# A change to a kernel

A Trainium2 kernel in raw Bass. Each change is traced through the code before it is run; then its result is given, and at the end why.

## The inputs

From the reference program:

~~~python
kernel_name = 'mk_gnn_ffn_d2_gnn_r16_f707b8'
~~~

The reference program's inputs, by name, type and shape:

~~~text
x: float32 [3125, 256]
src: int32 [100000]
dst: int32 [100000]
edge_attr_64: float32 [100000, 64]
L0_gnn_W1: float32 [320, 512]
L0_gnn_b1: float32 [512]
L0_gnn_W2: float32 [512, 256]
L0_gnn_b2: float32 [256]
L0_ffn_gate_w: float32 [256, 16]
L0_ffn_gate_b: float32 [16]
L0_ffn_w1: float32 [16, 256, 512]
L0_ffn_w2: float32 [16, 256, 512]
L0_ffn_w3: float32 [16, 512, 256]
L1_gnn_W: float32 [256, 256]
L1_gnn_b: float32 [256]
L1_ffn_attention_mask: float32 [8, 1, 1, 256]
L1_ffn_wr: float32 [256, 1]
L1_ffn_br: float32 [1]
L1_ffn_w1: float32 [256, 1024]
L1_ffn_b1: float32 [1024]
L1_ffn_w2: float32 [1024, 256]
L1_ffn_b2: float32 [256]
~~~

## The kernel

This version passes the check below. Parts that the changes do not touch are left out, as marked.

~~~python
from contextlib import ExitStack
import concourse.bass as bass
from concourse import mybir
ALU = mybir.AluOpType
ACT = mybir.ActivationFunctionType
AX = mybir.AxisListType
F32 = mybir.dt.float32
BF16 = mybir.dt.bfloat16
F16 = mybir.dt.float16
I32 = mybir.dt.int32
U32 = mybir.dt.uint32
N = 3125
NT = 25
D = 256
NE = 100000
E0 = 782
EL = NE - 127 * E0
EC = 784
CH = 782
SL = 1848
SLP = 1920
NSB = SLP // 128
NB8 = SL // 8
KT = 44
KR = 126
GE = 1024
NG = 98
NQ = NG + NT - 1
LASTROW = (NE - GE) // 8
PADS = NG * GE - NE
RA = 8
G_ALL = 24
DB = 6
NX = 16
HID = 512
NS = 64
SC = 1024
PADNODE = 4095
YS = 1024.0
KEEP = 1561
NR = 13
LNEPS = 1e-5
NW = 3
LANE0 = (0, 22, 43)
RG = 4
NAB = 8
AB0 = 2
NEV = 4
OHR = 8
ABANK = (5, 7, 1)
SUM_AT, SQ_AT, XT_AT, PART_AT = 4, 20, 41, 47
NCS = EC // 8
OHS = ((0, 9), (9, 18), (18, NT))
G0 = 4
HB = 28600
SHIFTS = (27, 23, 19, 15, 11, 7, 3, 0)
GROUPS = [list(range(a, min(a + 4, NT))) for a in range(0, NT, 4)]
COMB = [list(range(a, min(a + 2, NT))) for a in range(0, NT, 2)]
NSY = 3
NYV = 8
GROUPS3 = [list(range(a, min(a + 4, NR))) for a in range(0, NR, 4)]
NGR = len(GROUPS)
PASSES = [list(range(0, 10)), list(range(10, 19)), list(range(19, 25))]
PAIRS = [[p[i:i + 2] for i in range(0, len(p), 2)] for p in PASSES]
ALL_PAIRS = [pr for p in PAIRS for pr in p]
NP_ = len(ALL_PAIRS)
TBANK = [7] * 10 + [7, 0, 1]
OBANK = [3] * 5 + [6] * 5 + [6, 2, 7]
RS1 = 1
RS2 = RS1 + NGR
RS3 = RS2 + len(COMB)
(V_CST, V_DF, V_NM0, V_IDX, V_YIDX, V_SHIFT0, V_COLS, V_M, V_SLOT, V_SLOT1, V_SLOT2, V_EI, V_IDS, V_DEG, V_DINV, V_TWO, V_RID,
 V_GID, V_SID) = range(1, 20)
P_STA, P_CNT, P_ROW, P_POS, P_CW, P_IDS, P_TWO, P_RID = range(1, 9)
A_CNT, A_EXP, A_CW, A_DEG = range(1, 5)
class Cut:
    def __init__(self, arena, at=0):
        self.arena, self.at = arena, at
    def __call__(self, shape, dt=F32):
        n = 1
        for s in shape:
            n *= s
        words = n if dt not in (BF16, F16) else (n + 1) // 2
        assert self.at + words <= HB, (self.at, words)
        v = self.arena[:, self.at:self.at + words]
        self.at += words
        if dt in (BF16, F16):
            v = v.bitcast(dt)[:, 0:n]
        elif dt != F32:
            v = v.bitcast(dt)
        if len(shape) == 2:
            v = v.rearrange("p (a b) -> p a b", b=shape[1])
        elif len(shape) == 3:
            v = v.rearrange("p (a b c) -> p a b c", b=shape[1], c=shape[2])
        return v
class Lane:
    def __init__(self, e):
        self.e, self.got, self.n, self.at = e, {}, {}, None
    def wait_ge(self, sem, val):
        if val > self.got.get(sem.name, 0):
            self.e.wait_ge(sem, val)
            self.got[sem.name] = val
    def done(self, ins, sem):
        ins.then_inc(sem, 1)
        self.n[sem.name] = self.n.get(sem.name, 0) + 1
        self.at = (sem, self.n[sem.name])
        return self.at
    def hold(self):
        if self.at:
            self.wait_ge(*self.at)
def bc(ap, axis, n):
    v = ap.unsqueeze(axis)
    shape = list(v.shape)
    shape[axis] = n
    return v.broadcast_to(shape)
def row(v):
    return v.rearrange("(a n) -> a n", a=1)
def lane_slot(i):
    return LANE0[i % NW] + i // NW
def accumulator(n, i):
    if n == 0:
        return i // 2, i % 2
    if n == 1:
        return (5 + i // 2, i % 2) if i < 4 else ((i - 4) // 2, i % 2)
    return 3 + i // 2, i % 2
def y_rows(k):
    return min(KR * (k + 1), NT * 128)
def part_slot(h):
    return PART_AT + 4 * h // 3
def before_slot(i, q):
    return G0 + ((NB8 - G0) * (4 * i + q)) // (4 * NS)
def program(nc, x, src, dst, attr, gW1, gb1, gW2, gb2, gate_w, gate_b, ew1, ew2, ew3,
            cW, cb, amask, wr, br, fw1, fb1, fw2, fb2, out):
    ctx = ExitStack()
    with ctx:
        def sb(name, shape, dt=F32):
            return ctx.enter_context(nc.sbuf_tensor(name, shape, dt))
        def sem(name):
            return ctx.enter_context(nc.semaphore(name))
        def sems(name, n):
            return [sem(f"{name}{i}") for i in range(n)]
        PS = [ctx.enter_context(nc.psum_tensor(f"ps{i}", [128, 512], F32)) for i in range(8)]
        X = sb("X", [128, NT, D])
        XB = sb("XB", [128, NT, D])
# ... lines 145 to 163 left out
        cbr = sb("cbr", [128, D])
        wrr = sb("wrr", [128, D])
        brr = sb("brr", [128, 1])
        fb1c = sb("fb1c", [128, 8])
        fb2r = sb("fb2r", [128, D])
        CB = sb("CB", [128, SLP], BF16)
        BB = sb("BB", [128, SLP], BF16)
# ... lines 171 to 209 left out
        tab = sb("tab", [128, 8, 15], I32)
        late = sb("late", [128, NR])
        slo = sb("slo", [128, EC], BF16)
        shi = sb("shi", [128, EC], BF16)
# ... lines 214 to 218 left out
        xt_d = nc.dram_tensor("xt_scr", [NT * 128, D], F32).ap()
        y2_d = nc.dram_tensor("y2_scr", [NT * 256, D], F32).ap()
        a_d = nc.dram_tensor("a_scr", [SL * 75 * 128], F16).ap()
        xh_d = nc.dram_tensor("xh_scr", [NT * 128, D], F32).ap()
        x3_d = nc.dram_tensor("x3_scr", [NT * 128, D], F32).ap()
        y_d = nc.dram_tensor("y_scr", [NT * 128, 512], F16).ap()
        dc_d = nc.dram_tensor("dc_scr", [CH * 128], I32).ap()
        sc_d = nc.dram_tensor("sc_scr", [CH * 128], I32).ap()
        cnt_d = nc.dram_tensor("cnt_scr", [SLP], F32).ap()
# ... lines 228 to 257 left out
        TOP = HB - 3 * SLP
# ... lines 259 to 270 left out
        CT = ca([2, 512])
# ... lines 272 to 275 left out
        HT = ca([2, 4, 512])
# ... lines 277 to 279 left out
        def part_of(g, c):
            n = 128 * len(GROUPS[g])
            if c < 2:
                return part[:, 1024 * g + n * c:1024 * g + n * c + n]
            return XB[:, GROUPS[g][0]:GROUPS[g][-1] + 1, :].rearrange("p t d -> p (t d)")[:, n * (c - 2):n * (c - 1)]
        ca = Cut(arena, mlp_end)
        idb = ca([NT, 2], BF16)
        M = ca([NX, NT, 2], BF16)
# ... lines 288 to 333 left out
        cz = ca([2, D])
        jk = ca([D])
        wsum = ca([NT])
        wm = ca([NT])
        ca = Cut(arena)
        XT3 = ca([2, 2, 512])
        HT3 = ca([8, 512])
        xg = ca([NR, D])
        ohr = ca([8, 128, 4], BF16)
        x3g = ca([NR, D])
        yz = ca([2, D])
        cmp3 = ca([15, NT], BF16)
# ... lines 346 to 358 left out
        pl = ca([NT], I32)
        hi1 = ca([NT, NR], BF16)
        rid = ca([NT, 2 * NR], BF16)
        ids = ca([NR])
        gid = ca([NR], U32)
        sid = ca([NR], U32)
        wg = ca([NR])
        p3 = pos3.rearrange("p a b -> p (a b)")
        assert ca.at <= KT * 256 + NT * 256
# ... lines 368 to 375 left out
        ld_e1, ld_e2, ld_e3 = sems("ld_e1_", NW), sems("ld_e2_", NW), sems("ld_e3_", NW)
        ld_xs = sems("ld_xs", 4)
        st_ys = sems("st_ys", 4)
        ld_g = sems("ld_g", RG)
        ld_ab = sems("ld_ab", NAB)
        st_x3, st_out, st_fin = sem("st_x3"), sem("st_out"), sem("st_fin")
        ld_xg = sems("ld_xg", len(GROUPS3))
        g_iota = sem("g_iota")
        (a_part, a_seg, a_cry, a_sum, a_sq, a_rs, a_xh0, a_xt, a_ct, a_ht, a_xh1, a_xt1, a_once, a_cols, a_xT, a_silu, a_adj,
# ... lines 385 to 393 left out
        (p_once, p_drel, p_seg, p_part, p_deg, p_xt, p_tp, p_hid, p_out, p_gt, p_gm, p_xT, p_h1, p_h2, p_y,
         p_cols, p_adj, p_k, p_t3, p_conv, p_tot, p_xt3, p_h3, p_y3) = (sem("p_" + n) for n in (
            "once", "drel", "seg", "part", "deg", "xt", "tp", "hid", "out", "gt", "gm", "xT", "h1", "h2", "y",
            "cols", "adj", "k", "t3", "conv", "tot", "xt3", "h3", "y3"))
        def sync_program(eng):
# ... lines 399 to 410 left out
            for k in range(NQ):
# ... lines 412 to 449 left out
                if k == 30:
                    eng.dma_start(cbr[:, :], row(cb).broadcast_to([128, D])).then_inc(ld_w1, 16)
                    eng.dma_start(wrr[:, :], wr.rearrange("d o -> o d").broadcast_to([128, D])).then_inc(ld_w1, 16)
                if k == 32:
                    eng.dma_start(brr[:, :], br.rearrange("(a n) -> a n", a=1).broadcast_to([128, 1])).then_inc(ld_w1, 16)
                    eng.dma_start(fb1c[:, :], fb1.rearrange("(c p) -> p c", p=128), allow_slow_non_contiguous=True).then_inc(ld_w1, 16)
                    eng.dma_start(fb2r[:, :], row(fb2).broadcast_to([128, D])).then_inc(ld_w1, 16)
# ... lines 457 to 490 left out
            def adjacency_out(m):
                n = min(16, SL - 16 * m)
                e.wait_ge(a_adj, 4 * m + n // 4)
                eng.dma_start(a_d[m * 16 * 75 * 128:(m * 16 + n) * 75 * 128].rearrange("(s p b) -> p s b", p=75, b=128),
                              ev[0:75, m % NEV, 0:n, :]).then_inc(st_A[m % NEV], 16)
# ... lines 496 to 512 left out
            for i in range(NS + 1):
                while i < NS and 2 * (m + 1) <= before_slot(i, 0):
                    adjacency_out(m)
                    m += 1
                if i and i - 1 + NW < NS:
                    expert_weights(i - 1 + NW)
                if i == NS - 2:
# ... lines 520 to 537 left out
            def y_out(g):
                a, b = COMB[g][0], COMB[g][-1] + 1
                if g >= NSY:
                    e.wait_ge(st_y[g % NSY], 16 * (g // NSY))
                e.wait_ge(v_yl, b)
                eng.dma_start(y_d[a * 128:b * 128, :].rearrange("(t p) d -> p t d", p=128), yhl[:, a:b, :]).then_inc(st_y[g % NSY], 16)
# ... lines 544 to 557 left out
            e.wait_ge(st_out, 16 * (NP_ + 2))
            e.wait_ge(st_fin, 16 * NR)
        def pool_program(eng):
            e = Lane(eng)
            def iota(ap, pattern, sem_, base=0, cm=0):
                eng.iota(ap, pattern=pattern, base=base, channel_multiplier=cm,
                         allow_small_or_imprecise_dtypes=True).then_inc(sem_, 1)
# ... lines 565 to 585 left out
            iota(tab[:, 7, :], [[1, 15]], g_iota, base=1)
            iota(late[:, :], [[128, NR]], g_iota, cm=1)
            eng.memset(onesb[:, :], 1.0).then_inc(g_iota, 1)
            e.wait_ge(v_once, V_IDX)
            e.wait_ge(st_dc, 96)
            for into, frm in ((Dg, dc_d), (Sg, sc_d)):
                for k in range(NSB):
                    e.wait_ge(p_seg, 30 + 3 * (k + NSB * (into is Sg)))
                    eng.indirect_dma_start(into[:, k, :], None, frm.rearrange("(i c) -> i c", c=128),
                                           bass.IndirectOffsetOnAxis(ap=cidx[:, k:k + 1], axis=0)).then_inc(ld_DS, 16)
            def tokens(i):
                m = lane_slot(i)
                e.wait_ge(v_once, V_IDS)
                e.wait_ge(st_xt, 16 * NGR)
                e.wait_ge(p_xT, i - 3)
                eng.indirect_dma_start(xsb[:, i % 4, :], None, xt_d,
                                       bass.IndirectOffsetOnAxis(ap=tok_in[:, m:m + 1], axis=0)).then_inc(ld_xs[i % 4], 16)
            for i in range(4):
                tokens(i)
            for i in range(NS):
                if i + 4 < NS:
                    tokens(i + 4)
                m = lane_slot(i)
                e.wait_ge(v_yb, i + 1)
                eng.indirect_dma_start(
                    y2_d, bass.IndirectOffsetOnAxis(ap=tok_out[:, m:m + 1], axis=0), yb[:, i % 4, :], None,
                    bounds_check=NT * 256 - 1, oob_is_err=False).then_inc(st_ys[i % 4], 16)
            for k in range(KT):
                for g in range((y_rows(k) - 1) // 256 + 1):
                    e.wait_ge(st_y[g % NSY], 16 * (g // NSY + 1))
                e.wait_ge(p_k, k - NYV + 1)
                for i in range(NEV):
                    e.wait_ge(st_A[i], 16 * len(range(i, (SL + 15) // 16, NEV)))
                eng.indirect_dma_start(yv[0:KR, k, :], None, y_d[0:y_rows(k), :],
                                       bass.IndirectOffsetOnAxis(ap=yidx[0:KR, k:k + 1], axis=0)).then_inc(ld_yv[k % NYV], 16)
            def results(g):
                a, b = g[0], g[-1] + 1
                e.wait_ge(v_res, b)
                eng.dma_start(xh_d[a * 128:b * 128, :].rearrange("(t p) d -> p t d", p=128), XB[:, a:b, :]).then_inc(st_x3, 16)
                eng.dma_start(x3_d[a * 128:b * 128, :].rearrange("(t p) d -> p t d", p=128), X[:, a:b, :]).then_inc(st_x3, 16)
                f = min(b, NT - 1)
                if a < f:
                    eng.dma_start(out[a * 128:f * 128, :].rearrange("(t p) d -> p t d", p=128), X[:, a:f, :]).then_inc(st_out, 16)
                if b == NT:
                    for i, j in ((0, 48), (48, N - (NT - 1) * 128)):
                        eng.dma_start(out[(NT - 1) * 128 + i:(NT - 1) * 128 + j, :], X[i:j, NT - 1, :]).then_inc(st_out, 16)
            for pr in ALL_PAIRS:
                results(pr)
            def pull(r, into, frm, sem_):
                e.wait_ge(v_once, V_GID)
                e.wait_ge(st_x3, 16 * 2 * NP_)
                e.wait_ge(p_k, KT * len(PASSES))
                eng.indirect_dma_start(into[:, r, :], None, frm,
                                       bass.IndirectOffsetOnAxis(ap=gid[:, r:r + 1], axis=0)).then_inc(sem_, 16)
            for r in range(NR):
                pull(r, xg, xh_d, ld_xg[r // 4])
            for r in range(NR):
                e.wait_ge(p_h3, 2 * r + 1)
                pull(r, x3g, x3_d, ld_xg[r // 4])
            for r in range(NR):
                e.wait_ge(v_y, r + 1)
                e.wait_ge(v_once, V_SID)
                e.wait_ge(st_out, 16 * (NP_ + 2))
                eng.indirect_dma_start(
                    out, bass.IndirectOffsetOnAxis(ap=sid[:, r:r + 1], axis=0), x3g[:, r, :], None,
                    bounds_check=N - 1, oob_is_err=False).then_inc(st_fin, 16)
        def scalar_program(eng):
            e = Lane(eng)
            eng.dma_start(X[:, 0:NT - 1, :], x[0:(NT - 1) * 128, :].rearrange("(t p) d -> p t d", p=128)).then_inc(ld_x, 16)
            e.wait_ge(v_pad, 3)
            for a, b in ((0, 48), (48, N - (NT - 1) * 128)):
                eng.dma_start(X[a:b, NT - 1, :], x[(NT - 1) * 128 + a:(NT - 1) * 128 + b, :]).then_inc(ld_x, 16)
            def normalize(t, sem_):
                eng.activation(XB[:, t, :], X[:, t, :], ACT.Identity, bias=nm[:, t:t + 1],
                               scale=rs[:, t:t + 1]).then_inc(sem_, 1)
            def x_turned(t):
                e.wait_ge(p_xt, t + 1)
                eng.activation(XB[:, t, :], PS[7][:, 0:256], ACT.Identity).then_inc(a_xt, 1)
            def parts_out(*units):
                for u in units:
                    e.wait_ge(p_part, units[-1] + 1)
                    e.wait_ge(a_xt, GROUPS[u // 4][-1] + 1)
                    eng.activation(part_of(u // 4, u % 4), PS[u % 4][:, 0:128 * len(GROUPS[u // 4])], ACT.Identity).then_inc(a_part, 1)
            e.wait_ge(v_goff, 2)
            for m in range(NQ):
                if m == 13:
                    e.wait_ge(p_once, P_CNT)
                    for q in range(4):
                        ins = eng.activation(counts[0:1, 480 * q:480 * q + 480], PS[q][0:1, 0:480], ACT.Identity)
                    ins.then_inc(a_once, 1)
                if XT_AT + 1 <= m < XT_AT + 1 + NT:
                    x_turned(m - XT_AT - 1)
                for u in range(4 * NGR):
                    if m == part_slot(2 * u + 1) + 1 and u % 4 != 2:
                        parts_out(*((u,) if u % 4 < 2 else (u - 1, u)))
                window = eng.value_load(hqi[0:1, m:m + 1], min_val=0, max_val=NT - 1)
                e.wait_ge(p_seg, m + 1)
                if m + 1 < NQ:
                    eng.activation(carry[:, m % 2, :], PS[4 + m % 3][:, 0:65], ACT.Identity,
                                   scale=keep[:, m + 1:m + 2]).then_inc(a_cry, 1)
                e.wait_ge(a_seg, m)
                eng.activation(agg[:, bass.ds(window, 1), :].rearrange("p a b -> p (a b)"), PS[4 + m % 3][:, 0:65],
                               ACT.Identity).then_inc(a_seg, 1)
                for t in range(2 * (m - SUM_AT), min(2 * (m - SUM_AT) + 2, NT)):
                    if t >= 0:
                        e.wait_ge(ld_x, 48)
                        eng.activation(XB[:, t, :], X[:, t, :], ACT.Identity, scale=1.0 / D,
                                       accum_out=mv[:, t, 0:1]).then_inc(a_sum, 1)
                for t in range(2 * (m - SQ_AT), min(2 * (m - SQ_AT) + 2, NT)):
                    if t >= 0:
                        e.wait_ge(v_once, V_NM0)
                        e.wait_ge(a_sum, t + 1)
                        eng.activation(XB[:, t, :], X[:, t, :], ACT.Square, bias=nm[:, t:t + 1],
                                       accum_out=mv[:, t, 1:2]).then_inc(a_sq, 1)
                if m == SQ_AT + 13:
                    e.wait_ge(a_sq, NT)
                    eng.activation(rs[:, :], mv[:, :, 1], ACT.Sqrt, bias=epsc[:, 0:1], scale=1.0 / D).then_inc(a_rs, 1)
                if XT_AT - 1 <= m < XT_AT - 1 + NT:
                    e.wait_ge(v_once, V_SHIFT0)
                    normalize(m - XT_AT + 1, a_xh0)
            def turned(gi):
                if gi < NGR:
                    n = 128 * len(GROUPS[gi])
                    e.wait_ge(p_tp, gi + 1)
                    e.wait_ge(p_hid, 4 * (gi - 1))
                    e.wait_ge(v_agg, gi + 1)
                    eng.activation(CT[0:64, gi % 2, 0:n], PS[7][0:64, 0:n], ACT.Identity).then_inc(a_ct, 1)
            def gate_in(gi, c):
                if 0 <= gi < NGR:
                    n = 128 * len(GROUPS[gi])
                    e.wait_ge(p_gt, 2 * gi + c + 1)
                    if gi:
                        e.wait_ge(p_gm, GROUPS[gi][0])
                    eng.activation(XT1[:, c, 0:n], PS[c][:, 0:n], ACT.Identity).then_inc(a_xt1, 1)
            def relu(gi, c):
                if gi < NGR:
                    n = 128 * len(GROUPS[gi])
                    e.wait_ge(v_hp, 4 * gi + c + 1)
                    eng.activation(HT[:, gi % 2, c, 0:n], HT[:, gi % 2, c, 0:n], ACT.Relu,
                                   bias=b1g[:, c:c + 1]).then_inc(a_ht, 1)
# ... lines 726 to 748 left out
            for h in range(2):
                to = (CB, BB)[h]
                for q in range(4):
                    n = min(512, SLP - 512 * q)
                    e.wait_ge(p_cols, 4 * h + q + 1)
                    eng.activation(to[:, 512 * q:512 * q + n], PS[4 + q % 2][:, 0:n], ACT.Identity).then_inc(a_cols, 1)
            e.wait_ge(p_once, P_CW)
            eng.activation(cWT[:, :, :], PS[7][:, :].rearrange("p (a b) -> p a b", b=256), ACT.Identity).then_inc(a_once, 1)
            def tokens_turned(i):
                e.wait_ge(p_xT, i + 1)
                e.wait_ge(p_h2, i - 1)
                eng.activation(xT[:, i % 2, :], PS[4][:, 0:256], ACT.Identity).then_inc(a_xT, 1)
            def adjacency(first, end):
                for h in range(2 * first, 2 * end):
                    m = h // 4
                    e.wait_ge(p_adj, h + 1)
                    if m >= NEV:
                        e.wait_ge(st_A[m % NEV], 16 * (m // NEV))
                    eng.activation(ev[0:75, m % NEV, 4 * (h % 4):4 * (h % 4) + 4, :],
                                   PS[ABANK[h % 3]][0:75, :].rearrange("p (s b) -> p s b", b=128),
                                   ACT.Identity).then_inc(a_adj, 1)
# ... lines 770 to 780 left out
            eng.activation(dinv[:, :], dinv[:, :], ACT.Sqrt).then_inc(a_once, 1)
            for gi, g in enumerate(COMB):
                a, b = g[0], g[-1] + 1
                e.wait_ge(v_ag2, b)
# ... lines 785 to 787 left out
                for t in g:
# ... lines 789 to 791 left out
                    e.wait_ge(p_h2, NS)
                    eng.activation(yhl[:, t, 0:256], XB[:, t, :], ACT.Identity, scale=YS).then_inc(a_yh, 1)
            for q, pr in enumerate(ALL_PAIRS):
                a, b, n = pr[0], pr[-1] + 1, 128 * len(pr)
                for t in pr:
                    e.wait_ge(v_ev, t + 1)
                    eng.activation(XB[:, t, :], XB[:, t, :], ACT.Identity, scale=dinv[:, t:t + 1]).then_inc(a_scl, 1)
                e.wait_ge(p_t3, q + 1)
                if q > 1:
# ... lines 801 to 807 left out
                for t in pr:
                    normalize(t, a_xh3)
            def selected_turned(gi):
                n = 128 * len(GROUPS3[gi])
                for c in range(2):
                    e.wait_ge(p_xt3, 2 * gi + c + 1)
                    e.wait_ge(p_h3, 8 * (gi - 1))
                    e.wait_ge(p_k, KT * len(PASSES))
                    eng.activation(XT3[:, gi % 2, c, 0:n], PS[c][:, 0:n], ACT.Identity).then_inc(a_xt3, 1)
            selected_turned(0)
            for gi, g in enumerate(GROUPS3):
                n = 128 * len(g)
                for c in range(8):
                    e.wait_ge(p_h3, 8 * gi + c + 1)
                    if gi:
                        e.wait_ge(p_y3, GROUPS3[gi - 1][-1] + 1)
                    eng.activation(HT3[:, c, 0:n], PS[3 + c % 2][:, 0:n], ACT.Gelu_apprx_tanh,
                                   bias=fb1c[:, c:c + 1]).then_inc(a_h3, 1)
                if gi + 1 < len(GROUPS3):
                    selected_turned(gi + 1)
        def vector_program(eng):
            e = Lane(eng)
            def own(ins):
                e.done(ins, v_own)
            def stats(t, sem_):
                e.hold()
                own(eng.bn_stats(st6[:, t, :], X[:, t, :]))
                e.hold()
                e.done(eng.bn_aggr(mv[:, t, :], st6[:, t, :]), sem_)
            def shift(a, b, sem_):
                e.hold()
                own(eng.reciprocal(rs[:, a:b], rs[:, a:b]))
                e.hold()
                e.done(eng.scalar_tensor_tensor(nm[:, a:b], mv[:, a:b, 0], -1.0, rs[:, a:b], ALU.mult, ALU.mult), sem_)
# ... lines 842 to 867 left out
            e.hold()
            e.done(eng.tensor_scalar(goff, tmp, 128.0, float(LASTROW), ALU.mult, ALU.min), v_goff)
            own(eng.tensor_scalar(sel[0:NG, :], tmp[0:NG, :], iop[0:NG, 0:1], None, ALU.is_equal))
            e.done(eng.tensor_copy(Df[0:NG, :], Di[0:NG, :]), v_once)
# ... lines 872 to 882 left out
            def chunks_begun(k):
                e.wait_ge(g_iota, 6)
                e.wait_ge(p_seg, k // 5)
                e.done(eng.tensor_scalar(flags[0:NG, k % 5, :], io16j[0:NG, :], cst[0:NG, k:k + 1], None, ALU.is_ge), v_cmp)
            for k in range(3):
                chunks_begun(k)
            def columns_one():
                e.wait_ge(g_iota, G_ALL)
                e.wait_ge(ld_cnt, 32)
                own(eng.tensor_tensor(us1[:, :], cnt128[:, :], ioj[:, :], ALU.subtract))
                own(eng.tensor_scalar(sp2, spread[:, :], 0.0, None, ALU.is_ge))
                e.hold()
                own(eng.scalar_tensor_tensor(spread[:, :], spread[:, :], 2.0, sp2, ALU.is_le, ALU.mult))
                own(eng.tensor_scalar(n75[:, :], us1[:, :], 75.0, -75.0, ALU.mult, ALU.add))
                e.done(eng.tensor_scalar(cidx[:, :], cnt128[:, :], -1.0, None, ALU.add), v_once)
            def rows_of_y():
                e.wait_ge(p_once, P_ROW)
                own(eng.scalar_tensor_tensor(nod[0:KR, :], PS[2][0:KR, 0:KT], -3.0, nod[0:KR, :], ALU.mult, ALU.add))
                e.hold()
                e.done(eng.tensor_scalar(yidx[0:KR, :], nod[0:KR, :], float(NT * 128 - 1), None, ALU.min), v_once)
            def sources():
                e.wait_ge(ld_src, 48)
                own(eng.tensor_scalar(s1, srci, 7, None, ALU.logical_shift_right))
                own(eng.tensor_scalar(s2, srci, 127, None, ALU.bitwise_and))
                e.hold()
                own(eng.tensor_copy(slo[:, :], s2))
                own(eng.tensor_copy(shi[:, :], s1))
            def rest_one(k):
                s, a = k % DB, k % RA
                e.wait_ge(ld_ring[k % RA], 16 * (k // RA + 1))
                e.wait_ge(ld_ring[(k + 1) % RA], 16 * ((k + 1) // RA + 1))
                e.wait_ge(p_seg, k - DB + 2)
                e.done(eng.tensor_tensor(r1f[:, s:s + 2, :, :], ringf[:, a:a + 2, :, :], ringb[:, a:a + 2, :, :, 1],
                                         ALU.subtract), v_r1)
# ... lines 917 to 962 left out
            def both_parts(gi, c):
                if gi < NGR:
                    n = 128 * len(GROUPS[gi])
                    e.wait_ge(p_hid, 4 * gi + c + 1)
                    e.wait_ge(a_part, 4 * gi + c + 1)
                    if gi > 1:
                        e.wait_ge(p_out, GROUPS[gi - 2][-1] + 1)
                    e.done(eng.tensor_tensor(HT[:, gi % 2, c, 0:n], PS[3 + c % 2][:, 0:n], part_of(gi, c), ALU.add), v_hp)
# ... lines 971 to 1062 left out
            e.hold()
            own(eng.tensor_scalar(ei[:, :], io64f[:, :], float(NX - 1), None, ALU.min))
            e.hold()
            own(eng.tensor_tensor(newx[:, 1:NS], ei[:, 1:NS], ei[:, 0:NS - 1], ALU.not_equal))
# ... lines 1067 to 1083 left out
            def onehots(g):
                e.wait_ge(a_cols, 8)
                e.wait_ge(p_adj, 2 * (g - OHR + 1))
                o = 4 * (g % OHR)
                cols = [c[:, 8 * g:8 * g + 8].rearrange("p (g r) -> p g r", r=2) for c in (CB, BB)]
                own(eng.tensor_tensor(ohc[:, o:o + 4, :, :], bc(iob2[:, 0:75, :], 1, 4), bc(cols[0], 2, 75), ALU.is_equal))
                e.done(eng.tensor_tensor(ohb[:, o:o + 4, :, :], bc(iob2[:, :, :], 1, 4), bc(cols[1], 2, 128), ALU.is_equal),
                       v_onehot)
            made = [0]
            def make_until(n):
                while made[0] < min(n, NB8):
                    onehots(made[0])
                    made[0] += 1
            def count_step(c):
                if c < NCS:
                    e.wait_ge(p_deg, c - 3)
                    o = 4 * (c % 4)
                    own(eng.tensor_tensor(ohh[:, o:o + 4, :, :], bc(iob2[:, 0:NT, :], 1, 4),
                                          bc(shi[:, 8 * c:8 * c + 8].rearrange("p (g r) -> p g r", r=2), 2, NT), ALU.is_equal))
                    e.done(eng.tensor_tensor(ohl[:, o:o + 4, :, :], bc(iob2[:, :, :], 1, 4),
                                             bc(slo[:, 8 * c:8 * c + 8].rearrange("p (g r) -> p g r", r=2), 2, 128),
                                             ALU.is_equal), v_ohl)
# ... lines 1106 to 1167 left out
            def conv_pair(q):
                pr = ALL_PAIRS[q]
                e.wait_ge(ld_w1, 16 * 5)
                e.wait_ge(p_conv, pr[-1] + 1)
                for i, t in enumerate(pr):
                    e.hold()
                    own(eng.tensor_tensor(cz[:, i, :], PS[OBANK[q]][:, 256 * i:256 * i + 256], cbr[:, :], ALU.add))
# ... lines 1175 to 1179 left out
                for t in pr:
                    e.wait_ge(a_xh3, t + 1)
                    e.hold()
                    own(eng.tensor_tensor_reduce(out=jk, in0=XB[:, t, :], in1=wrr[:, :], scale=1.0, scalar=0.0,
                                                 op0=ALU.mult, op1=ALU.add, accum_out=wsum[:, t:t + 1]))
                    e.done(eng.tensor_tensor(X[:, t, :], X[:, t, :], XB[:, t, :], ALU.add), v_res)
            q = 0
            for n in range(len(PASSES)):
# ... lines 1188 to 1192 left out
                e.hold()
                for i, t in enumerate(PASSES[n]):
                    b, h = accumulator(n, i)
                    e.wait_ge(v_yl, t + 1)
# ... lines 1197 to 1201 left out
            e.hold()
            own(eng.tensor_scalar(wsum, wsum, brr[:, 0:1], None, ALU.add))
            e.hold()
            own(eng.tensor_copy(wm, wsum))
            own(eng.tensor_scalar(jk[:, 0:1], padc[:, :], -1.0, 1.0, ALU.mult, ALU.add))
            own(eng.tensor_scalar(jk[:, 1:2], padc[:, :], -3.0e38, None, ALU.mult))
            def pads_last(ap):
                e.hold()
                own(eng.scalar_tensor_tensor(ap[:, NT - 1:NT], ap[:, NT - 1:NT], jk[:, 0:1], jk[:, 1:2], ALU.mult, ALU.add))
            pads_last(wm)
            e.wait_ge(g_iota, G_ALL)
            for r in range(7):
                own(eng.tensor_scalar(tab[:, r, :], tab[:, 7, :], SHIFTS[r], None, ALU.logical_shift_left))
            e.hold()
            e.done(eng.tensor_scalar(vv, wm, 0.0, 0.0, ALU.is_ge, ALU.add, accum_out=cnt3[:, 0:1]), v_cnt3)
            e.wait_ge(p_tot, 1)
            own(eng.tensor_scalar(one[:, 2:3], PS[5][:, 0:1], float(KEEP), None, ALU.is_lt))
# ... lines 1219 to 1225 left out
            own(eng.memset(thr, 0))
            for r, sh in enumerate(SHIFTS):
                n = 15 if r < 7 else 7
                e.hold()
# ... lines 1230 to 1235 left out
                own(eng.tensor_scalar(hit[:, 0:n], PS[5][:, 0:n], one[:, 1:2], 0.0, ALU.is_ge, ALU.add,
                                      accum_out=one[:, 3:4]))
                e.hold()
                own(eng.tensor_copy(cand[:, 0:1], one[:, 3:4]))
                e.hold()
                own(eng.tensor_scalar(cand[:, 0:1], cand[:, 0:1], sh, None, ALU.logical_shift_left))
                e.hold()
                own(eng.tensor_tensor(thr, thr, cand[:, 0:1], ALU.bitwise_or))
            e.hold()
            own(eng.tensor_tensor(one[:, 4:5], thr.bitcast(F32), one[:, 0:1], ALU.mult))
            e.hold()
            own(eng.tensor_scalar(two[:, 0:NT], wm, one[:, 4:5], None, ALU.is_gt))
            e.done(eng.tensor_scalar(two[:, NT:2 * NT], wm, one[:, 4:5], None, ALU.is_equal), v_once)
            e.wait_ge(p_once, P_TWO)
            for i in range(2):
                own(eng.tensor_tensor_scan(inc3[:, i, :], ones[:, 0:NT], PS[6][:, i * NT:(i + 1) * NT], 0.0,
                                           ALU.mult, ALU.add))
            e.hold()
            own(eng.tensor_tensor(p3, inc3.rearrange("p a b -> p (a b)"), PS[6][:, 0:2 * NT], ALU.subtract))
            e.hold()
            own(eng.tensor_tensor(p3, p3, PS[5][:, 0:2 * NT], ALU.add))
            own(eng.tensor_scalar(one[:, 5:6], inc3[:, 0, NT - 1:NT], -1.0, float(KEEP), ALU.mult, ALU.add))
            e.hold()
            own(eng.scalar_tensor_tensor(keepm, pos3[:, 1, :], one[:, 5:6], two[:, NT:2 * NT], ALU.is_lt, ALU.mult))
            e.hold()
            own(eng.tensor_tensor(keepm, keepm, two[:, 0:NT], ALU.add))
            own(eng.scalar_tensor_tensor(vv, pos3[:, 1, :], one[:, 5:6], pos3[:, 0, :], ALU.min, ALU.add))
            e.hold()
            own(eng.scalar_tensor_tensor(vv, keepm, -4096.0, vv, ALU.mult, ALU.add))
            e.hold()
            own(eng.tensor_scalar(posi, vv, 4096.0, None, ALU.add))
            own(eng.memset(rlo, 0.0))
            e.hold()
            own(eng.tensor_scalar(pl, posi, 127, None, ALU.bitwise_and))
            e.hold()
            own(eng.tensor_copy(rlo[:, 0:NT], pl))
            own(eng.tensor_scalar(rhi, posi, 7, None, ALU.logical_shift_right))
            e.hold()
            for c in range(4):
                own(eng.tensor_tensor(ohr[:, 2 * c:2 * c + 2, :, :], bc(iob4[:, :, :], 1, 2),
                                      bc(rlo[:, 8 * c:8 * c + 8].rearrange("p (g r) -> p g r", r=4), 2, 128), ALU.is_equal))
            own(eng.tensor_tensor(hi1, bc(rhi, 2, NR), bc(io16[:, 0:NR], 1, NT), ALU.is_equal))
            e.hold()
            own(eng.tensor_scalar(rid[:, :, 0:NR], hi1, iop[:, 0:1], None, ALU.mult))
            e.done(eng.tensor_tensor(rid[:, :, NR:2 * NR], hi1, bc(iob25[:, :], 2, NR), ALU.mult), v_once)
            e.wait_ge(p_once, P_RID)
            own(eng.tensor_copy(ids, PS[2][:, 0:NR]))
            e.hold()
            own(eng.scalar_tensor_tensor(ids, PS[2][:, NR:2 * NR], 128.0, ids, ALU.mult, ALU.add))
            e.hold()
            e.done(eng.tensor_copy(gid, ids), v_once)
            own(eng.tensor_scalar(late[:, :], late[:, :], float(KEEP), 100000.0, ALU.is_ge, ALU.mult))
            e.hold()
            e.done(eng.tensor_tensor(sid, ids, late[:, :], ALU.add), v_once)
            for r in range(NR):
                e.wait_ge(ld_xg[r // 4], 16 * len(GROUPS3[r // 4]))
                e.hold()
                own(eng.tensor_tensor_reduce(out=jk, in0=xg[:, r, :], in1=wrr[:, :], scale=1.0, scalar=0.0,
                                             op0=ALU.mult, op1=ALU.add, accum_out=wg[:, r:r + 1]))
                e.hold()
                own(eng.tensor_scalar(wg[:, r:r + 1], wg[:, r:r + 1], brr[:, 0:1], None, ALU.add))
            for gi, g in enumerate(GROUPS3):
                for r in g:
                    e.wait_ge(p_y3, r + 1)
                    e.hold()
                    own(eng.tensor_tensor(yz[:, r % 2, :], PS[(5, 6, 2, 7)[r % 4]][:, 0:256], fb2r[:, :], ALU.add))
                    e.wait_ge(ld_xg[gi], 32 * len(g))
                    e.hold()
                    e.done(eng.scalar_tensor_tensor(x3g[:, r, :], yz[:, r % 2, :], wg[:, r:r + 1], x3g[:, r, :],
                                                    ALU.mult, ALU.add), v_y)
        def tensor_program(eng):
            e = Lane(eng)
            e.wait_ge(v_cmp, 1)
            eng.matmul(PS[7][:, 0:NQ], ones[0:NG, :], cmpg[0:NG, :], start=True, stop=True).then_inc(p_once, 1)
            e.wait_ge(v_once, V_DF)
            for hf in range(2):
                for r in range(4):
                    ins = eng.matmul(PS[4 + hf][:, r * NQ:(r + 1) * NQ], Dr[:, 4 * hf + r, :], sel[0:NG, :], start=True, stop=True)
                ins.then_inc(p_drel, 1)
            def chunks_of_slots(k):
                e.wait_ge(v_cmp, k + 2)
                for q in range(4):
                    ins = eng.matmul(PS[q][0:1, 0:480], ones16[0:NG, 0:1], flags[0:NG, k % 5, 480 * q:480 * q + 480],
                                     start=(k == 0), stop=(k == 7))
                if k == 7:
                    ins.then_inc(p_once, 1)
            for k in range(3):
                chunks_of_slots(k)
            def x_turned(t):
                e.wait_ge(a_xh0, t + 1)
                e.wait_ge(a_xt, t)
                e.wait_ge(v_goff, 1)
                eng.transpose(PS[7][:, 0:128], XB[:, t, 0:128], ident[:, :])
                eng.transpose(PS[7][:, 128:256], XB[:, t, 128:256], ident[:, :]).then_inc(p_xt, 1)
            def x_part(h):
                u, i = h // 2, h % 2
                g, c = GROUPS[u // 4], u % 4
                e.wait_ge(v_once, V_YIDX)
                e.wait_ge(ld_w0, 16 * 7)
                e.wait_ge(a_xt, g[-1] + 1)
                e.wait_ge(a_part, u - 3)
                ins = eng.matmul(PS[c][:, 0:128 * len(g)], w1b[:, i, c * 128:(c + 1) * 128],
                                 XB[:, g[0]:g[-1] + 1, i * 128:(i + 1) * 128], start=(i == 0), stop=(i == 1))
                if i:
                    ins.then_inc(p_part, 1)
            for m in range(NQ):
                z, s, k = PS[4 + m % 3], m % DB, m // 2
                e.wait_ge(v_lo, k + 1)
                e.wait_ge(v_oh, k + 1)
                e.wait_ge(a_seg, m - 2)
                for r in range(8):
                    hot = oh[:, 2 * s + r // 4, :, r % 4]
                    eng.matmul(z[:, 0:65], hot, lo[:, s, r, :], start=(r == 0), stop=False)
                    e.wait_ge(v_r1, k + 1)
                    eng.matmul(z[:, 0:64], hot, r1b[:, s, r, :, 1], start=False, stop=False)
                    e.wait_ge(ld_ring[m % RA], 16 * (m // RA + 1))
                    ins = eng.matmul(z[:, 0:64], hot, ringb[:, m % RA, r, :, 1], start=False, stop=(m == 0 and r == 7))
                if m:
                    e.wait_ge(a_cry, m)
                    ins = eng.matmul(z[:, 0:65], ident[:, :], carry[:, (m - 1) % 2, :], start=False, stop=True)
                ins.then_inc(p_seg, 1)
                if m % 2 and 3 <= m < 13:
                    chunks_of_slots(m // 2 + 2)
                if m == 29:
# ... lines 1360 to 1368 left out
            def turn(bank, tiles, src_of, parts, sem_):
                for j, t in enumerate(tiles):
                    ins = eng.transpose(PS[bank][0:parts, j * 128:(j + 1) * 128], src_of(t), ident[:, :])
                ins.then_inc(sem_, 1)
            def turned(gi):
                if gi < NGR:
                    e.wait_ge(v_agg, gi + 1)
                    e.wait_ge(a_ct, gi)
                    turn(7, GROUPS[gi], lambda t: agg[:, t, 0:64], 64, p_tp)
            def gate_in(gi, c):
                if 0 <= gi < NGR:
                    e.wait_ge(a_xh1, GROUPS[gi][-1] + 1)
                    e.wait_ge(a_xt1, 2 * gi + c - 1)
                    turn(c, GROUPS[gi], lambda t: XB[:, t, c * 128:(c + 1) * 128], 128, p_gt)
            def hidden(gi, c):
                if gi < NGR:
                    n, s = 128 * len(GROUPS[gi]), gi % 2
                    e.wait_ge(v_hp, 4 * gi + c - 1)
                    e.wait_ge(a_part, 4 * NGR)
                    e.wait_ge(a_ct, gi + 1)
                    eng.matmul(PS[3 + c % 2][:, 0:n], w1a[:, c * 128:(c + 1) * 128], CT[0:64, s, 0:n], start=True,
                               stop=True).then_inc(p_hid, 1)
            turned(0)
            for gi in range(NGR + 2):
# ... lines 1393 to 1398 left out
                if 0 < gi <= NGR:
                    g, s = GROUPS[gi - 1], (gi - 1) % 2
                    for j, t in enumerate(g):
                        z = PS[2 + 3 * (t % 2)][:, 0:256]
                        e.wait_ge(v_x1, t - 1)
# ... lines 1404 to 1417 left out
                if 0 <= gi - 2 < NGR:
                    g = GROUPS[gi - 2]
                    e.wait_ge(v_lg, gi - 2)
                    for j, t in enumerate(g):
                        for c in range(2):
                            e.wait_ge(a_xt1, 2 * (gi - 2) + c + 1)
# ... lines 1424 to 1434 left out
            for h in range(2):
                for q in range(4):
                    e.wait_ge(a_cols, 4 * h + q - 1)
                    for k in range(4 * q, min(4 * q + 4, NSB)):
                        ins = eng.transpose(PS[4 + q % 2][:, 128 * (k % 4):128 * (k % 4) + 128], (Cf, Bf)[h][:, k, :], ident[:, :])
                    ins.then_inc(p_cols, 1)
# ... lines 1441 to 1446 left out
            ins.then_inc(p_once, 1)
            for q, (a, b) in enumerate(OHS):
                e.wait_ge(v_once, (V_SLOT, V_SLOT1, V_SLOT2)[q])
                for t in range(a, b):
                    for j in range(2):
                        ins = eng.matmul(PS[2][:, 0:128].rearrange("p (c m) -> p c m", c=2), ohs[:, t, :, j],
                                         mov.rearrange("p (c t) m j -> p t c m j", c=2)[:, t, :, :, j],
                                         start=(t == 0 and j == 0), stop=(t == NT - 1 and j == 1))
            ins.then_inc(p_once, 1)
            def tokens_turned(i):
                e.wait_ge(ld_xs[i % 4], 16 * (i // 4 + 1))
                e.wait_ge(a_xT, i)
                e.wait_ge(a_cols, 8)
                eng.transpose(PS[4][:, 0:128], xsb[:, i % 4, 0:128], ident[:, :])
                eng.transpose(PS[4][:, 128:256], xsb[:, i % 4, 128:256], ident[:, :]).then_inc(p_xT, 1)
            def adjacency(first, end):
                for g in range(first, end):
                    e.wait_ge(a_once, A_CW)
                    e.wait_ge(v_onehot, g + 1)
                    for x_ in range(2):
                        h = 2 * g + x_
                        e.wait_ge(a_adj, h - 2)
                        for r in range(4 * x_, 4 * x_ + 4):
                            o = 4 * (g % OHR) + r // 2
                            ins = eng.matmul(PS[ABANK[h % 3]][0:75, 128 * (r % 4):128 * (r % 4) + 128], ohc[:, o, :, r % 2],
                                             ohb[:, o, :, r % 2], start=True, stop=True)
                        ins.then_inc(p_adj, 1)
            def count(c):
                if c < NCS:
                    e.wait_ge(v_ohl, c + 1)
                    for r in range(8):
                        o = 4 * (c % 4) + r // 2
                        ins = eng.matmul(PS[3][:, 0:NT], ohl[:, o, :, r % 2], ohh[:, o, :, r % 2],
                                         start=(c == 0 and r == 0), stop=(c == NCS - 1 and r == 7))
                    ins.then_inc(p_deg, 1)
            adjacency(0, G0)
# ... lines 1483 to 1521 left out
            def conv_turn(q):
                pr = ALL_PAIRS[q]
                e.wait_ge(a_scl, pr[-1] + 1)
                e.wait_ge(v_ev, PASSES[0 if q < 5 else 1 if q < 10 else 2][-1] + 1)
                e.wait_ge(a_ct2, q)
                for c in range(2):
                    for j, t in enumerate(pr):
                        ins = eng.transpose(PS[TBANK[q]][:, c * 256 + j * 128:c * 256 + (j + 1) * 128],
                                            XB[:, t, c * 128:(c + 1) * 128], ident[:, :])
                ins.then_inc(p_t3, 1)
            def conv_mm(q):
                pr = ALL_PAIRS[q]
                e.wait_ge(a_ct2, q + 1)
                if q:
                    e.wait_ge(v_x3, ALL_PAIRS[q - 1][-1] + 1)
                for j, t in enumerate(pr):
                    for c in range(2):
                        ins = eng.matmul(PS[OBANK[q]][:, 256 * j:256 * j + 256], CT2[:, q % 2, c, j * 128:(j + 1) * 128],
                                         cWT[:, c, :], start=(c == 0), stop=(c == 1))
                    ins.then_inc(p_conv, 1)
            e.wait_ge(a_adj, SL // 4)
            e.wait_ge(v_yb, NS)
            for n, tiles in enumerate(PASSES):
                for k in range(KT):
                    o = n * KT + k
                    e.wait_ge(ld_ab[o % NAB], 16 * (o // NAB + 1))
                    e.wait_ge(ld_yv[k % NYV], 16 * (k // NYV + 1))
                    for i, t in enumerate(tiles):
                        b, h = accumulator(n, i)
                        if n == 1 and i > 3:
                            e.wait_ge(v_ev, 6)
                        if n == 2:
                            e.wait_ge(v_x3, 10)
                            e.wait_ge(v_ev, 10 if i < 4 else 12)
                        z = PS[b][:, 256 * h:256 * h + 256]
                        lhs = ab[0:KR, (o + AB0) % NAB, i * 128:(i + 1) * 128]
                        eng.matmul(z, lhs, yv[0:KR, k, 0:256], start=(k == 0 and h == 0), stop=False)
                        ins = eng.matmul(z, lhs, yv[0:KR, k, 256:512], start=False,
                                         stop=(k == KT - 1 and (h == 1 or i == len(tiles) - 1)))
                    ins.then_inc(p_k, 1)
                    if n and k % 8 == 3 and k < KT - 4:
                        conv_turn(5 * (n - 1) + k // 8)
                    if n and k % 8 == 7 and k < KT - 4:
                        conv_mm(5 * (n - 1) + k // 8)
            for q in range(10, NP_):
                conv_turn(q)
                conv_mm(q)
            def total(r):
                n = 1 if r == 0 else 15 if r < 8 else 7
                e.wait_ge(v_cnt3, r + 1)
                e.wait_ge(v_ev, NT)
                eng.matmul(PS[5][:, 0:n], ones[:, :], cnt3[:, 0:n], start=True, stop=True).then_inc(p_tot, 1)
            for r in range(9):
                total(r)
            e.wait_ge(v_once, V_TWO)
            eng.matmul(PS[5][:, 0:2 * NT], tri[:, :], two, start=True, stop=True)
            eng.matmul(PS[6][:, 0:2 * NT], ones[:, :], two, start=True, stop=True).then_inc(p_once, 1)
            e.wait_ge(v_once, V_RID)
            e.wait_ge(v_x3, NT)
            for t in range(NT):
                ins = eng.matmul(PS[2][:, 0:2 * NR], ohr[:, t // 4, :, t % 4], rid[:, t, :], start=(t == 0), stop=(t == NT - 1))
            ins.then_inc(p_once, 1)
            def selected_turned(gi):
                g = GROUPS3[gi]
                e.wait_ge(a_ct2, NP_)
                e.wait_ge(ld_f, 32)
                e.wait_ge(a_xt3, 2 * gi)
                for c in range(2):
                    for j, r in enumerate(g):
                        e.wait_ge(ld_xg[r // 4], 16 * len(GROUPS3[r // 4]))
                        ins = eng.transpose(PS[c][:, j * 128:(j + 1) * 128], xg[:, r, c * 128:(c + 1) * 128], ident[:, :])
                    ins.then_inc(p_xt3, 1)
            selected_turned(0)
            for gi, g in enumerate(GROUPS3):
                n, s = 128 * len(g), gi % 2
                for c in range(8):
                    z = PS[3 + c % 2]
                    e.wait_ge(a_h3, 8 * gi + c - 1)
                    for i in range(2):
                        e.wait_ge(a_xt3, 2 * gi + i + 1)
                        ins = eng.matmul(z[:, 0:n], f1[:, i, c * 128:(c + 1) * 128], XT3[:, s, i, 0:n], start=(i == 0), stop=(i == 1))
                    ins.then_inc(p_h3, 1)
                if gi + 1 < len(GROUPS3):
                    selected_turned(gi + 1)
                for j, r in enumerate(g):
                    z = PS[(5, 6, 2, 7)[r % 4]][:, 0:256]
                    e.wait_ge(v_y, r - 3)
                    e.wait_ge(v_once, V_SID)
                    for c in range(8):
                        e.wait_ge(a_h3, 8 * gi + c + 1)
                        ins = eng.matmul(z, HT3[:, c, j * 128:(j + 1) * 128], f2[:, c, :], start=(c == 0), stop=(c == 7))
                    ins.then_inc(p_y3, 1)
        block = ctx.enter_context(nc.Block())
        block.sync(sync_program)
        block.gpsimd(pool_program)
        block.scalar(scalar_program)
        block.vector(vector_program)
        block.tensor(tensor_program)
_INS = ["x", "src", "dst", "edge_attr_64", "L0_gnn_W1", "L0_gnn_b1", "L0_gnn_W2", "L0_gnn_b2", "L0_ffn_gate_w",
        "L0_ffn_gate_b", "L0_ffn_w1", "L0_ffn_w2", "L0_ffn_w3", "L1_gnn_W", "L1_gnn_b", "L1_ffn_attention_mask",
        "L1_ffn_wr", "L1_ffn_br", "L1_ffn_w1", "L1_ffn_b1", "L1_ffn_w2", "L1_ffn_b2"]
_OUTS = [((3125, 256), "float32")]
def kernel(**inputs):
    import numpy as _np
    import concourse.bacc as _bacc
    from concourse import mybir as _mybir
    from concourse.bass_utils import run_bass_kernel_spmd as _run
    nc = _bacc.Bacc("TRN2", target_bir_lowering=False, num_devices=1)
    arrays, args = {}, []
    for name in _INS:
        a = _np.ascontiguousarray(inputs[name])
        arrays[f"in_{name}_dram"] = a
        args.append(nc.dram_tensor(f"in_{name}_dram", a.shape, _mybir.dt.from_np(a.dtype), kind="ExternalInput").ap())
    for i, (shape, dtype) in enumerate(_OUTS):
        args.append(nc.dram_tensor(f"out_{i}_dram", shape, _mybir.dt.from_np(_np.dtype(dtype)), kind="ExternalOutput").ap())
    program(nc, *args)
    r = _run(nc, [arrays], core_ids=[0])
    return r.results[0]["out_0_dram"]
~~~

## The check

Each version is built for the chip and then run in the instruction-level simulator with its race detector on. The run must end, and the outputs must be finite and agree with the reference within bounds. A version can fail by a data race, a semaphore race, a deadlock, NaN or inf, wrong values, a read of memory that it has not written, or a refusal by the build. The simulator fills memory that was never written with NaN and refuses most reads of bytes that still belong to an earlier tile.

## Change 1, to the kernel above

~~~diff
--- before.py
+++ after.py
@@ -58,7 +58,8 @@
 COMB = [list(range(a, min(a + 2, NT))) for a in range(0, NT, 2)]
 NSY = 3
 NYV = 8
-GROUPS3 = [list(range(a, min(a + 4, NR))) for a in range(0, NR, 4)]
+GROUPS3 = [[0]] + [list(range(a, a + 4)) for a in range(1, NR, 4)]
+IN3 = [gi for gi, g in enumerate(GROUPS3) for _ in g]
 NGR = len(GROUPS)
 PASSES = [list(range(0, 10)), list(range(10, 19)), list(range(19, 25))]
 PAIRS = [[p[i:i + 2] for i in range(0, len(p), 2)] for p in PASSES]
@@ -637,18 +638,38 @@
                 e.wait_ge(p_k, KT * len(PASSES))
                 eng.indirect_dma_start(into[:, r, :], None, frm,
                                        bass.IndirectOffsetOnAxis(ap=gid[:, r:r + 1], axis=0)).then_inc(sem_, 16)
-            for r in range(NR):
-                pull(r, xg, xh_d, ld_xg[r // 4])
-            for r in range(NR):
-                e.wait_ge(p_h3, 2 * r + 1)
-                pull(r, x3g, x3_d, ld_xg[r // 4])
-            for r in range(NR):
+            def selected(r):
+                pull(r, xg, xh_d, ld_xg[IN3[r]])
+            def residual(r):
+                pull(r, x3g, x3_d, ld_xs[IN3[r]])
+            def result(r):
                 e.wait_ge(v_y, r + 1)
                 e.wait_ge(v_once, V_SID)
                 e.wait_ge(st_out, 16 * (NP_ + 2))
                 eng.indirect_dma_start(
                     out, bass.IndirectOffsetOnAxis(ap=sid[:, r:r + 1], axis=0), x3g[:, r, :], None,
                     bounds_check=N - 1, oob_is_err=False).then_inc(st_fin, 16)
+            for r in range(5):
+                selected(r)
+            e.wait_ge(p_h3, 6)
+            residual(0)
+            for j in range(4):
+                e.wait_ge(p_h3, 9 + 2 * j)
+                selected(5 + j)
+                e.wait_ge(p_h3, 10 + 2 * j)
+                residual(1 + j)
+            result(0)
+            for r in range(1, 5):
+                result(r)
+                residual(r + 4)
+            for j in range(4):
+                e.wait_ge(p_h3, 17 + 2 * j)
+                selected(9 + j)
+            for r in range(5, 9):
+                result(r)
+                residual(r + 4)
+            for r in range(9, NR):
+                result(r)
         def scalar_program(eng):
             e = Lane(eng)
             eng.dma_start(X[:, 0:NT - 1, :], x[0:(NT - 1) * 128, :].rearrange("(t p) d -> p t d", p=128)).then_inc(ld_x, 16)
@@ -1287,19 +1308,19 @@
             own(eng.tensor_scalar(late[:, :], late[:, :], float(KEEP), 100000.0, ALU.is_ge, ALU.mult))
             e.hold()
             e.done(eng.tensor_tensor(sid, ids, late[:, :], ALU.add), v_once)
-            for r in range(NR):
-                e.wait_ge(ld_xg[r // 4], 16 * len(GROUPS3[r // 4]))
-                e.hold()
-                own(eng.tensor_tensor_reduce(out=jk, in0=xg[:, r, :], in1=wrr[:, :], scale=1.0, scalar=0.0,
-                                             op0=ALU.mult, op1=ALU.add, accum_out=wg[:, r:r + 1]))
-                e.hold()
-                own(eng.tensor_scalar(wg[:, r:r + 1], wg[:, r:r + 1], brr[:, 0:1], None, ALU.add))
             for gi, g in enumerate(GROUPS3):
                 for r in g:
+                    e.wait_ge(ld_xg[gi], 16 * len(g))
+                    e.hold()
+                    own(eng.tensor_tensor_reduce(out=jk, in0=xg[:, r, :], in1=wrr[:, :], scale=1.0, scalar=0.0,
+                                                 op0=ALU.mult, op1=ALU.add, accum_out=wg[:, r:r + 1]))
+                    e.hold()
+                    own(eng.tensor_scalar(wg[:, r:r + 1], wg[:, r:r + 1], brr[:, 0:1], None, ALU.add))
+                for r in g:
                     e.wait_ge(p_y3, r + 1)
                     e.hold()
                     own(eng.tensor_tensor(yz[:, r % 2, :], PS[(5, 6, 2, 7)[r % 4]][:, 0:256], fb2r[:, :], ALU.add))
-                    e.wait_ge(ld_xg[gi], 32 * len(g))
+                    e.wait_ge(ld_xs[gi], 16 * (NS // 4 + len(g)))
                     e.hold()
                     e.done(eng.scalar_tensor_tensor(x3g[:, r, :], yz[:, r % 2, :], wg[:, r:r + 1], x3g[:, r, :],
                                                     ALU.mult, ALU.add), v_y)
@@ -1588,7 +1609,7 @@
                 e.wait_ge(a_xt3, 2 * gi)
                 for c in range(2):
                     for j, r in enumerate(g):
-                        e.wait_ge(ld_xg[r // 4], 16 * len(GROUPS3[r // 4]))
+                        e.wait_ge(ld_xg[IN3[r]], 16 * len(GROUPS3[IN3[r]]))
                         ins = eng.transpose(PS[c][:, j * 128:(j + 1) * 128], xg[:, r, c * 128:(c + 1) * 128], ident[:, :])
                     ins.then_inc(p_xt3, 1)
             selected_turned(0)
@@ -1601,9 +1622,11 @@
                         e.wait_ge(a_xt3, 2 * gi + i + 1)
                         ins = eng.matmul(z[:, 0:n], f1[:, i, c * 128:(c + 1) * 128], XT3[:, s, i, 0:n], start=(i == 0), stop=(i == 1))
                     ins.then_inc(p_h3, 1)
-                if gi + 1 < len(GROUPS3):
-                    selected_turned(gi + 1)
+                if gi == 0:
+                    selected_turned(1)
                 for j, r in enumerate(g):
+                    if j == 2 and gi + 1 < len(GROUPS3):
+                        selected_turned(gi + 1)
                     z = PS[(5, 6, 2, 7)[r % 4]][:, 0:256]
                     e.wait_ge(v_y, r - 3)
                     e.wait_ge(v_once, V_SID)
~~~

### Trace

1. The diff, in order.
 - Constants: `GROUPS3` goes from [0..3],[4..7],[8..11],[12] to [0],[1..4],[5..8],[9..12]. `IN3` maps r to its group.
 - Pool: the three loops over r become `selected`, `residual` and `result` in a new interleaving. `selected` signals `ld_xg[IN3[r]]`; `residual` signals `ld_xs[IN3[r]]`. Buffers are `xg` and `x3g`, and DRAM `xh_d`, `x3_d`, `out`.
 - Vector: the `wg` work moves into the group loop. The wait before `x3g` becomes `ld_xs[gi] >= 16 * (NS // 4 + len(g))`.
 - Tensor, `selected_turned`: the `ld_xg` index uses `IN3`.
 - Tensor, main loop: `selected_turned(1)` follows group 0's hidden matmuls. Later ones sit before the third row of the preceding group's outputs.

2. Table sizes. NR = 13, and `range(1, 13, 4)` gives 1, 5, 9, so the last list is 9..12, ending exactly at 12. `IN3` is [0, 1,1,1,1, 2,2,2,2, 3,3,3,3], 13 entries. `ld_xg` has four members before and after, and `ld_xs` has four, so index 3 is legal. The largest group is 4, so n = 512 fits `XT3`'s and `HT3`'s 512 columns and one PSUM bank. Group 0 has n = 128.

3. Can old increments of `ld_xs` satisfy a new wait? `tokens(i)` runs for i = 0..63 and adds 16 to `ld_xs[i % 4]`: 16 times each, 256. NS // 4 = 16. The new targets are 16 * 17 = 272 for group 0 and 16 * 20 = 320 for groups 1 to 3. These are the full totals, so no partial set of DMA completions can meet them. The Trainium skill's page on DMA warns about two transfers in flight on one semaphore where an intermediate value is waited on. Here the wait is for the complete sum, so all rows of the group have landed.

4. Can the new increments disturb the old `ld_xs` waits? Tensor waits `ld_xs[i % 4], 16 * (i // 4 + 1)`, at most 256. `pull` waits `p_k >= KT * len(PASSES)` = 132, and those matmuls come after the token transposes on Tensor (its program order, also through `v_yb, NS`). The token waits have therefore passed before the first residual is issued. Closed by the `p_k` line.

5. `ld_xg` totals. Group 0 gets one transfer, 16; groups 1 to 3 get four each, 64. Vector waits `16 * len(g)` and Tensor `16 * len(GROUPS3[IN3[r]])`, the same full values. Residuals no longer add to them, so a residual cannot stand in for a selected row.

6. Pool's thresholds against Tensor, first trips. `p_h3` reaches 8, 16, 24, 32 at the ends of the groups. Pool issues selected 0..4 without any `p_h3` wait. Tensor's `selected_turned(0)` needs row 0, and hidden steps 1..8 follow. Pool passes `p_h3 >= 6` and issues residual 0. `selected_turned(1)` needs `ld_xg[1] >= 64`, whose rows 1..4 are already issued, and `a_xt3 >= 2` from the first scalar call. Scalar reaches its second call after group 0's eight Gelus, which need only `p_h3` 1..8. No cycle.

7. Middle trip, group 1. Scalar's Gelus wait for `p_y3 >= 1`; Tensor issues row 0's output after `selected_turned(1)` and needs `a_h3 >= 8`, available. Could Tensor's hidden steps need something behind that Gelu wait? They need `a_h3 >= 8 + c - 1` and `a_xt3` up to 4, both reachable. Pool passes 9, 10, ..., 16 and issues selected 5..8 and residual 1..4. Tensor issues outputs for rows 1 and 2, then `selected_turned(2)`, which needs `ld_xg[2] >= 64`; those four were released by `p_h3` 9, 11, 13, 15. Row 4 then waits `v_y >= 1`, which needs residual 0 and `p_y3 >= 1`. Both exist.

8. Does group 2's residual release form a loop? Pool does result 0, then result r and residual r + 4 for r = 1..4. Result 4 needs `v_y >= 5`; Vector's group 1 needs 320 on `ld_xs[1]` (rows 1..4, issued by `p_h3` 16) and `p_y3` up to 5, issued in Tensor's group 1. No later item is required. Then Pool waits 17, 19, 21, 23 and issues selected 9..12. Tensor meets `selected_turned(3)` in group 2 after rows 5 and 6, with `p_h3` at 24 and `v_y >= 2` and 3 needed. It waits for rows 9..12, which Pool issues without any output of group 2. Closed.

9. Last trip. Vector's group 2 needs residuals 5..8, issued in step 8, and outputs 5..8; rows 7 and 8 need `v_y >= 4` and 5. Vector produces 6..9. Pool's result 5..8 wait for those and release residuals 9..12. Tensor's rows 9..12 wait for `v_y` 6..9, none of which needs group 3's outputs. Vector row 9 then has 320 on `ld_xs[3]`. Pool finishes 13 results: `st_fin` 208, matching sync's `16 * NR`.

10. PSUM banks. Group gi's transposes write banks 0 and 1 after `a_xt3 >= 2 * gi`, meaning the previous group's copies are out. Hidden matmuls use banks 3 and 4; at group 1, c = 0 the wait is `a_h3 >= 7`, the Gelu of c = 6 on bank 3. Outputs use 5, 6, 2, 7 by r % 4: row 4 on bank 5 waits `v_y >= 1`, row 0's consumption. The moved `selected_turned` stands before a row's first matmul, so it splits no accumulation, and its banks differ from the output banks. First uses of 5, 6 and 2 stay behind `V_SID`, after Vector's reads; bank 7 is covered by `v_x3, NT`.

11. SBUF reuse. Scalar writes `XT3[gi % 2]` after `p_h3 >= 8 * (gi - 1)`: for group 2 that is 8, the end of group 0's reads of slot 0. `HT3` is rewritten after `p_y3` covers the whole previous group: 5 before group 2. Each `x3g` row is written by its residual, updated after the `ld_xs` wait, and stored after `v_y >= r + 1`. Rows are disjoint, so result 1 beside residual 5 shares no bytes. The old `2 * r + 1` gates vanish, but residual 0 now needs 6 instead of 1, and `pull` keeps its guards, so whatever earlier arena data lay there is protected at least as late; residual 12 follows `v_y >= 9`.

12. Vector neighbours. Does `wg` survive the move? Each reduce is preceded by `e.hold()`, as is the following add of `brr`. The next group's first hold targets the last `v_y`, which itself followed a hold. `jk` is rewritten only after a hold on the preceding instruction, and `yz[:, r % 2, :]` likewise. Thus `wg[:, r]` is complete before its scalar use. The skill's warning that same-engine read-after-write needs a semaphore is met.

13. DRAM. `x3_d` and `xh_d` reads wait for all `st_x3`. `out` scatters wait for `st_out`, and no residual touches `out`. Lines left out of `pool_program` and sync cannot be checked here; the printed token and pull code accounts for every printed `ld_xs` increment.

14. Forecast: nothing traced leaves an open hazard. The riskiest new access is Vector's read of `x3g` under the reused `ld_xs`; `e.wait_ge(ld_xs[gi], 16 * (NS // 4 + len(g)))` closes it with exact totals, and the `p_k` wait in `pull` separates the two uses. The interleaved Pool queue was the other risk, and all its waits resolve forward. The version should pass.

Verdict before the run: it passes the check (chance of passing: 92 in 100).

### Result

The version passed the check. It also gave the right result on a Trainium2 chip.

## Why change 1 passed

A near version deadlocked:

~~~text
DeadlockException: Deadlock detected!
simulate(): machine quiescent with 40 timeline(s) still parked — deadlock:
  Core 0: DVE waits for PL, PL waits for DVE.
  The program has branches, so an instruction said to be still to come may never run.
  Core 0: DVE is stuck at I-16553 (EventSemaphore, just before kernel.py:1314): ld_xg3 (Sem171) is 0 and must be >= 64. PL I-8655 (DMACopy, kernel.py:639) would add 16, but comes 20 instructio
~~~

From that version to this one:

~~~diff
--- before.py
+++ after.py
@@ -1309,12 +1309,12 @@
             e.hold()
             e.done(eng.tensor_tensor(sid, ids, late[:, :], ALU.add), v_once)
-            for r in range(NR):
-                e.wait_ge(ld_xg[IN3[r]], 16 * len(GROUPS3[IN3[r]]))
-                e.hold()
-                own(eng.tensor_tensor_reduce(out=jk, in0=xg[:, r, :], in1=wrr[:, :], scale=1.0, scalar=0.0,
-                                             op0=ALU.mult, op1=ALU.add, accum_out=wg[:, r:r + 1]))
-                e.hold()
-                own(eng.tensor_scalar(wg[:, r:r + 1], wg[:, r:r + 1], brr[:, 0:1], None, ALU.add))
             for gi, g in enumerate(GROUPS3):
+                for r in g:
+                    e.wait_ge(ld_xg[gi], 16 * len(g))
+                    e.hold()
+                    own(eng.tensor_tensor_reduce(out=jk, in0=xg[:, r, :], in1=wrr[:, :], scale=1.0, scalar=0.0,
+                                                 op0=ALU.mult, op1=ALU.add, accum_out=wg[:, r:r + 1]))
+                    e.hold()
+                    own(eng.tensor_scalar(wg[:, r:r + 1], wg[:, r:r + 1], brr[:, 0:1], None, ALU.add))
                 for r in g:
                     e.wait_ge(p_y3, r + 1)
~~~

The weakest place is the new order on Pool. `selected(9 + j)` stands behind `result(0)` and the loop with `result(1)` to `result(4)`, and each result waits `v_y, r + 1`. Vector must therefore reach `v_y` 5 without any row of the last group. It does, because the `wg` block now runs per group: before `v_y` 1 its only `ld_xg` wait is `ld_xg[0]` at 16, and before `v_y` 5 it adds only `ld_xg[1]` at 64, from rows 1..4 that Pool issues at the start.

The near version computed `wg` for all 13 rows first, with `e.wait_ge(ld_xg[IN3[r]], 16 * len(GROUPS3[IN3[r]]))`. At r = 9 that needs `ld_xg3` at 64 before any `v_y` increment exists. The message shows exactly this: DVE stuck at I-16553 with `ld_xg3` 0, the missing increments in Pool's later DMACopy I-8655, and each engine waiting for the other. Pool's stop is likely the `v_y` wait of `result(0)`; the message does not print it.

The rule comes from the code: a wait may not stand ahead of the increments that the other engine's queue needs before it can meet that wait. The residuals close separately: `ld_xs[gi]` is awaited at its full totals 272 and 320, above the tokens' 256.

The trace in hindsight. The forecast was right, but the real risk was closed only in part. Step 8 decides it: it ran Pool's results against `v_y` and rightly found "No later item is required". Its list for Vector's group 1 omits the `ld_xg[1]` wait at 64, and step 12 asked of the moved `wg` block only whether its values survive.

Step 11 is false in "protected at least as late". The old gates for residuals 8 and 12 were `p_h3` 17 and 25; the new order guarantees only 16 and 24. The `p_k` wait in `pull` remains, at 132.

Step 13 rests on left-out lines. The pass settles the queue-order doubt of steps 6 to 9 for the simulator, and the chip run gave the right result.

To carry over. When transfers on one queue are moved behind waits for another engine's results, list every wait that engine passes before the last of those results, including preparatory loops over all rows, and check for each result that no wait ahead of it needs a transfer now queued behind that result.
